# A change to a kernel

A Trainium2 kernel in raw Bass. Each change is traced through the code before it is run; then its result is given, and at the end why.

## The inputs

From the reference program:

~~~python
kernel_name = 'mk_adj_preln_d4_adj_r2_8f47ef'
~~~

The reference program's inputs, by name, type and shape:

~~~text
x: float32 [16, 512, 128]
adj: float32 [512, 512]
L0_gnn_W1: float32 [256, 128]
L0_gnn_b1: float32 [256]
L0_gnn_g1: float32 [256]
L0_gnn_be1: float32 [256]
L0_gnn_W2: float32 [128, 256]
L0_gnn_b2: float32 [128]
L0_gnn_g2: float32 [128]
L0_gnn_be2: float32 [128]
L1_gnn_Wg0: float32 [128, 128]
L1_gnn_bg0: float32 [128]
L1_gnn_Wg1: float32 [128, 128]
L1_gnn_bg1: float32 [128]
L1_gnn_Wih: float32 [4, 512, 128]
L1_gnn_Whh: float32 [4, 512, 128]
L1_gnn_bih: float32 [4, 512]
L1_gnn_bhh: float32 [4, 512]
L2_gnn_alpha_train: float32 [512]
L2_gnn_w: float32 [128, 128]
L2_gnn_d: float32 [128]
L2_gnn_fc_in_w: float32 [128, 128]
L2_gnn_fc_in_b: float32 [128]
L3_gnn_W1: float32 [128, 256]
L3_gnn_W2: float32 [256, 512]
L3_gnn_W3: float32 [512, 128]
~~~

## The kernel

This version passes the check below. Parts that the changes do not touch are left out, as marked.

~~~python
import numpy as np
def graph_stack_kernel(nc, d):
    import concourse.bass as bass
    from concourse import mybir
    from concourse.alu_op_type import AluOpType as ALU
    from contextlib import ExitStack, contextmanager
    from math import comb
    ACT = mybir.ActivationFunctionType
    AX = mybir.AxisListType
    f32, f32r = mybir.dt.float32, mybir.dt.float32r
    P, B, NT, D = d["x"].shape
    N = NT * P
# ... lines 13 to 15 left out
    SKIPS = d["L1_WihT"].shape[1]
    GATES = 4
    EPS = 1e-5
    STEPS = 8
    DT = 1.0 / STEPS
    PAIRS = B // 2
    QUADS = B // 4
    I_, F_, G_, O_ = range(GATES)
    KB = 3
    KI = (STEPS + KB) // KB
    assert KB * KI == STEPS + 1
    rows = {}
# ... lines 28 to 30 left out
        rows[name] = (at, n)
        at += n
    NVEC = at
    assert d["vectors"].shape == (P, NVEC)
    def as_f32(ap):
        return ap.bitcast(f32)
    def products(out, w, m, first, last):
        nc.tensor.matmul(out, w[0], m[0], start=first, stop=False)
        nc.tensor.matmul(out, w[0], m[1], start=False, stop=False)
        return nc.tensor.matmul(out, w[1], m[0], start=False, stop=last)
    with ExitStack() as top:
        def sb(ctx, name, shape, dt=f32, side=None):
            return ctx.enter_context(nc.sbuf_tensor(name, shape, dt, side=side))
        def sb2(ctx, name, shape, side=None):
            return sb(ctx, name + "_hi", shape, f32r, side), sb(ctx, name + "_lo", shape, f32r, side)
        in_stage = []
        windows = [sorted(nc.free_semaphores)[50 * n:50 * (n + 1)] for n in range(3)]
        def sem(ctx, name):
            in_stage.append(nc.alloc_semaphore(name=name, num=windows[0][len(in_stage)]))
            return in_stage[-1]
# ... lines 51 to 57 left out
        bank = [top.enter_context(nc.psum_tensor(f"bank{i}", [P, 512], f32)) for i in range(8)]
        X = sb(top, "X", [P, B, NT, D])
        adj = sb(top, "adj", [P, NT, N])
        ident = sb(top, "ident", [P, P])
        ones = sb(top, "ones", [P, P])
        vec = sb(top, "vec", [P, NVEC])
# ... lines 64 to 70 left out
        alpha_half = sb(top, "alpha_half", [P, NT])
        diag_col = sb(top, "diag_col", [P, NT])
        XN = [sb(top, f"XN{s}", [P, NT, D]) for s in range(2)]
# ... lines 74 to 81 left out
        def wait_apart(eng, semaphore, value):
            eng.wait_ge(semaphore, value)
            for engine, passed in s_passed:
                if engine is eng:
                    eng.sem_inc(passed, 1)
# ... lines 87 to 97 left out
        def ln_stats(dve, ln, q, of=None):
# ... lines 99 to 123 left out
        def ln_apply(act, ln, s, q, of=None):
            of = q if of is None else of
            act.wait_ge(ln.rstd_ready, ln.steps * q + ln.steps)
            wait_apart(act, ln.ready[s], q + 1)
            for t in range(NT):
                last = nc.scalar.activation(XN[s][:, t], X[:, bass.ds(2 * of + s, 1), t].rearrange("p a f -> p (a f)"), ACT.Relu,
                                            bias=shift[:, s, t:t + 1], scale=rstd[:, s, t:t + 1])
            last.then_inc(ln.xn_ready[s], 1)
        def ln_split(eng, ln, s, q, used=None, used_at=None):
            if used is not None:
                eng.wait_ge(used, used_at)
            wait_apart(eng, ln.xn_ready[s], q + 1)
            eng.tensor_copy(HN[s][0][:], XN[s][:]).then_inc(ln.hi_ready[s], 1)
            eng.wait_ge(ln.hi_ready[s], q + 1)
            eng.tensor_tensor(HN[s][1][:], XN[s][:], as_f32(HN[s][0][:]), ALU.subtract).then_inc(ln.ready[s], 1)
# ... lines 139 to 146 left out
        def ln_first_split(dve, ln):
            for s in range(2):
                ln_split(dve, ln, s, 0)
        def ln_taken(eng, ln, applied=1):
# ... lines 151 to 158 left out
        def ln_split_all(pool, ln, used, per=1):
# ... lines 160 to 176 left out
        wT = sb(lstm, "wT", [P, D])
        fc_n = sb(lstm, "fc_n", [P, D])
        WihT_at = nc.sbuf_base
        WihT = sb2(lstm, "WihT", [P, SKIPS, GATES * D])
        WhhT = sb2(lstm, "WhhT", [P, SKIPS - 1, GATES * D])
        wih_raw = nc.alloc_sbuf_tensor_at("Wih_raw", [P, SKIPS, GATES * D], f32, offset=WihT_at + 4 * SKIPS * GATES * D)
        whh_raw = nc.alloc_sbuf_tensor_at("Whh_raw", [P, SKIPS - 1, GATES * D], f32,
                                          offset=WihT_at + 4 * (3 * SKIPS - 1) * GATES * D)
        l1 = lstm.enter_context(ExitStack())
        AT_at = nc.sbuf_base
        AT = sb2(l1, "AT", [P, NT, N])
        AT_raw = nc.alloc_sbuf_tensor_at("AT_raw", [P, NT, N], f32, offset=AT_at + 4 * NT * N)
# ... lines 189 to 192 left out
        l0 = l1.enter_context(ExitStack())
        W1T = sb2(l0, "W1T", [P, C1 * P])
        W2T = sb(l0, "W2T", [P, C1, D])
# ... lines 196 to 201 stand in the diff
        bn_scale = sb(l0, "bn_scale", [P, C1 + 1])
        bn_shift = sb(l0, "bn_shift", [P, C1 + 1])
        l0a = l0.enter_context(ExitStack())
        AhT = sb2(l0a, "AhT", [P, NT, N])
        with stage() as c:
# ... lines 207 to 219 left out
            s_x = [sem(c, f"x_loaded_{k}") for k in range(QUADS + 1)]
# ... lines 221 to 226 stand in the diff
            s_row = sem(c, "row_sums_ready")
# ... lines 228 to 249 left out
            block = c.enter_context(nc.Block())
            @block.sync
            def _(sp):
                def load_x(k, b, n):
                    sp.dma_start(X[:, b:b + n], d["x"][:, b:b + n]).then_inc(s_x[k], 16)
                for t in range(NT):
# ... lines 256 to 261 stand in the diff
                for q in range(1, QUADS):
                    load_x(1 + q, 4 * q, 4)
                sp.dma_start(AT_raw[:], d["adjT"]).then_inc(s_lw, 16)
                sp.dma_start(wih_raw[:], d["L1_WihT"]).then_inc(s_lw, 16)
                sp.dma_start(whh_raw[:], d["L1_WhhT"][:, 1:SKIPS]).then_inc(s_lw, 16)
                sp.dma_start(adj[:], d["adj"]).then_inc(s_lw, 16)
                sp.dma_start(wT[:], d["L2_wT"]).then_inc(s_lw, 16)
                sp.dma_start(fc_n[:], d["L2_fc"]).then_inc(s_lw, 16)
                sp.wait_ge(s_lw, 96)
            @block.gpsimd
            def _(pool):
# ... lines 273 to 360 left out
            def _(act):
# ... lines 362 to 381 left out
                ln_apply(act, ln, 0, 0)
                ln_apply(act, ln, 1, 0)
# ... lines 384 to 389 stand in the diff
                def h1(q, s):
                    b = 2 * q + s
                    for h in range(C1):
                        wait_apart(act, s_w1, C1 * b + h + 1)
                        out = H1[:, h, bass.ds(b, 1)].rearrange("p a n -> p (a n)")
                        nc.scalar.activation(out, bank[2 + 2 * s + h][:], ACT.Identity, bias=col("b1", h)).then_inc(s_h1, 1)
# ... lines 396 to 419 left out
            def _(dve):
# ... lines 421 to 478 left out
                for t in range(NT):
                    nc.vector.tensor_scalar(bias_g0[:, t], bank[7][:, 0:D], rowsum[:, t:t + 1], None, ALU.mult)
                nc.vector.tensor_scalar(bias_g1[:], bank[6][:], col("bg1"), None, ALU.mult)
                dve.wait_ge(s_x[3], 16)
# ... lines 483 to 488 stand in the diff
            s_std = sem(c, "bn1_std_ready")
            s_sc = sem(c, "bn1_scale_ready")
            s_y = sem(c, "bn1_applied")
# ... lines 492 to 500 stand in the diff
                act.wait_ge(s_mv, 1)
                nc.scalar.activation(bn_std[:, 0:C1], bn[:, 0:C1, 1], ACT.Sqrt, bias=eps_col[:]).then_inc(s_std, 1)
                act.wait_ge(s_sc, 4)
                def bn1(b):
                    if b >= 4:
                        act.wait_ge(s_w2, b - 3)
                    for h in range(C1):
                        nc.scalar.activation(Y1[b % 4][:, h], H1[:, h, b], ACT.Relu,
                                             bias=bn_shift[:, h:h + 1], scale=bn_scale[:, h:h + 1]).then_inc(s_y, 1)
                for b in range(B):
                    bn1(b)
# ... lines 512 to 521 stand in the diff
                    last = nc.vector.bn_aggr(bn[:, h], st1[:, h].rearrange("p b k -> p (b k)"))
# ... lines 523 to 540 left out
            def _(pe):
                for b in range(B):
                    if b >= 4:
                        pe.wait_ge(s_o, b - 3)
                    for h in range(C1):
                        pe.wait_ge(s_y, C1 * b + h + 1)
                        last = nc.tensor.matmul(bank[b % 4][:], W2T[:, h], Y1[b % 4][:, h], start=(h == 0), stop=(h == C1 - 1))
                    last.then_inc(s_w2, 1)
        with stage() as c:
            Y2 = [sb(c, f"Y2_{s}", [P, N]) for s in range(4)]
            s_mv = sem(c, "bn2_mv_ready")
            s_std = sem(c, "bn2_std_ready")
            s_sc = sem(c, "bn2_scale_ready")
# ... lines 554 to 559 stand in the diff
            def _(act):
                act.wait_ge(s_mv, 1)
                nc.scalar.activation(bn_std[:, C1:C1 + 1], bn[:, C1, 1:2], ACT.Sqrt, bias=eps_col[:]).then_inc(s_std, 1)
                act.wait_ge(s_sc, 4)
# ... lines 564 to 582 stand in the diff
                        pe.wait_ge(s_x, b + 1)
                        for t in range(NT):
                            last = nc.tensor.transpose(bank[s][:, t * P:(t + 1) * P], Y2[s][:, t * P:(t + 1) * P], ident[:])
                        last.then_inc(s_t, 1)
            @block.vector
            def _(dve):
# ... lines 589 to 593 left out
                nc.vector.tensor_tensor(bn_scale[:, C1:C1 + 1], bn_rstd[:, C1:C1 + 1], col("g2"), ALU.mult).then_inc(s_sc, 1)
                dve.wait_ge(s_sc, 2)
                nc.vector.tensor_tensor(bn_shift[:, C1:C1 + 1], bn[:, C1, 0:1], bn_scale[:, C1:C1 + 1], ALU.mult).then_inc(s_sc, 1)
                dve.wait_ge(s_sc, 3)
                nc.vector.tensor_tensor(bn_shift[:, C1:C1 + 1], col("be2"), bn_shift[:, C1:C1 + 1], ALU.subtract).then_inc(s_sc, 1)
                def add(i):
# ... lines 600 to 626 stand in the diff
            AG2 = [sb2(c, f"AG2_{s}", [P, N]) for s in range(2)]
            T2 = [sb(c, f"T2_{s}", [P, N]) for s in range(2)]
# ... lines 629 to 644 left out
            s_H = sem(c, "l1_H_ready")
            block = c.enter_context(nc.Block())
            @block.tensor
            def _(pe):
# ... lines 649 to 684 left out
            def _(act):
# ... lines 686 to 698 left out
                def pair(q, first, left):
# ... lines 700 to 713 left out
                    if left >= 2:
# ... lines 715 to 723 stand in the diff
                ln_apply(act, ln, 0, 1)
# ... lines 725 to 730 left out
                H_out(PAIRS - 1, 1)
# ... lines 732 to 755 stand in the diff
                    dve.wait_ge(s_a1hi, 2 * q + s + 1)
                    nc.vector.tensor_tensor(AG[s][1][:], bank[s][:], as_f32(AG[s][0][:]), ALU.subtract).then_inc(s_a1lo, 1)
# ... lines 758 to 809 left out
        class Span:
# ... lines 811 to 826 left out
            def done(self, i, t):
                return self.steps0 + self.p * i + t
# ... lines 829 to 836 left out
        def prior(w, i, n):
# ... lines 838 to 841 left out
# ... lines 842 to 854 stand in the diff
            return C[:, STEPS - i, 0:2]
        H_EARLY = 4
        def fill_bank(i):
            return bank[5 if i % 2 == 0 else 1]
        with stage() as c:
# ... lines 860 to 868 stand in the diff
            s_scaled = sem(c, "F_and_R_scaled")
# ... lines 870 to 881 stand in the diff
# ... lines 882 to 888 left out
            block = c.enter_context(nc.Block())
# ... lines 890 to 896 left out
            def _(pool):
                def split_x(w, i, t, s):
                    n = w.done(i, t)
                    hi, lo = (w.view(part) for part in slot(w, i, t, s))
                    x = w.columns(H, i, t, s)
                    if t == 0 and w.before:
                        last = (2 * i + s + 1) * w.CB // w.before.CB - 1
                        for stream in range(2):
                            group = last if last % 2 == stream else last - 1
                            if group >= 0:
                                pool.wait_ge(s_hf[stream], w.before.done(group // 2, w.before.p - 1) + 1)
                    if n >= SLOTS:
                        pool.wait_ge(s_mm[s], summed[n - SLOTS])
                    nc.gpsimd.tensor_copy(hi, x).then_inc(s_xhi[s], 1)
                    pool.wait_ge(s_xhi[s], n + 1)
                    nc.gpsimd.tensor_tensor(lo, x, as_f32(hi), ALU.subtract).then_inc(s_x[s], 1)
# ... lines 913 to 930 left out
                def beside_p3(k):
                    if k == 0:
                        pool.wait_ge(s_Q, STEPS + 1)
                    if k < KB:
# ... lines 935 to 951 stand in the diff
                        pe.wait_ge(s_Q, i)
                    nc.tensor.matmul(out[:, 0:D], fc_n[:], Q(i), start=True, stop=True)
                    last = nc.tensor.matmul(out[:, D:2 * D], fcb_all[:], Q(i), start=True, stop=True)
                    if i == 0:
                        last = nc.tensor.matmul(out[:, 2 * D:3 * D], wTd[:], wT[:], start=True, stop=True)
# ... lines 957 to 972 stand in the diff
                        x = slot(w, i, t, s)
# ... lines 974 to 979 stand in the diff
# ... lines 980 to 983 left out
                            if g == O_ and t == 0 and w.done(i, t) > 0:
                                pe.wait_ge(s_hf[s], w.done(i, t))
# ... lines 986 to 989 left out
                        if t > 0:
                            for g in w.order(t):
                                wh = (WhhT[0][:, w.p - 2, g * P:(g + 1) * P], WhhT[1][:, w.p - 2, g * P:(g + 1) * P])
                                products(bank[4 * s + g][:, 0:w.CC], wh, (hs[s][0][:, 0:w.CC], hs[s][1][:, 0:w.CC]),
# ... lines 994 to 1001 stand in the diff
                for b in range(H_EARLY):
# ... lines 1003 to 1005 left out
            def _(act):
# ... lines 1007 to 1029 left out
            def _(dve):
# ... lines 1031 to 1055 left out
                def turn(w, i):
                    for n, (t, s) in enumerate(w.steps):
# ... lines 1058 to 1066 left out
                        else:
# ... lines 1068 to 1101 stand in the diff
        lstm.close()
        P2T_at = nc.sbuf_base
        P2T = sb2(l2, "P2T", [P, NT, N])
# ... lines 1105 to 1111 left out
        for name, shape in (("W1s", [P, H3A * P]), ("W2s", [P, H3A, H3B * P]), ("W3s", [P, H3B, D])):
            hi, at = placed(name + "_hi", shape, at)
            W_raw.append(placed(name + "_raw", shape, at, f32)[0])
            lo, at = placed(name + "_lo", shape, at)
# ... lines 1116 to 1118 left out
        P3T = sb2(l2, "P3T", [P, NT, N])
        U1 = [tuple(nc.alloc_sbuf_tensor_at(f"U1_{s}_{part}", [P, N], f32r, offset=chain_at + (2 * s + n) * 4 * N)
                    for n, part in enumerate(("hi", "lo"))) for s in range(2)]
        Ms = sb2(l2, "Ms", [P, KB, KI, D])
# ... lines 1123 to 1144 stand in the diff
            s_sq = sem(c, "l3_adj_squared")
# ... lines 1146 to 1160 left out
            s_z1 = sem(c, "l2_z1_lo_ready")
# ... lines 1162 to 1174 stand in the diff
                sp.dma_start(W_raw[1][:], d["L3_W2"]).then_inc(s_w3, 16)
                sp.dma_start(W_raw[2][:], d["L3_W3"]).then_inc(s_w3, 16)
                sp.wait_ge(s_adj, 16)
                sp.wait_ge(s_w3, 48)
            @block.tensor
            def _(pe):
                def h_turn(b):
                    pe.wait_ge(s_hx, b - H_EARLY + 1)
# ... lines 1183 to 1204 stand in the diff
                        last = nc.tensor.transpose(bank[3 * s][:, t * P:(t + 1) * P], XN[s][:, t], ident[:])
                    last.then_inc(s_y, 1)
                    aggregate(bank[3 * s + 1][:], HN[s], PT).then_inc(s_y, 1)
                    aggregate(bank[3 * s + 2][:], HN[s], P2T).then_inc(s_y, 1)
# ... lines 1209 to 1231 left out
                def quad(g, more):
# ... lines 1233 to 1238 left out
                    if more:
# ... lines 1240 to 1245 stand in the diff
                            pe.wait_ge(s_t1, NT * g + t - 1)
# ... lines 1247 to 1252 left out
                    for t in range(NT):
                        if t >= 2:
# ... lines 1255 to 1269 stand in the diff
                quad(QUADS - 1, False)
            @block.scalar
            def _(act):
                def y_hi(q, s):
                    for k in range(KB):
                        act.wait_ge(s_y, KB * (2 * q + s) + k + 1)
# ... lines 1276 to 1285 left out
                def quad(g, more):
# ... lines 1287 to 1307 left out
                    if not more:
# ... lines 1309 to 1311 left out
                        for raw, (hi, lo) in zip(W_raw, W_split):
                            nc.scalar.activation(hi[:], raw[:], ACT.Copy).then_inc(s_w3hi, 1)
                    if more:
# ... lines 1315 to 1331 stand in the diff
                    quad(g, True)
                quad(QUADS - 1, False)
            @block.gpsimd
            def _(pool):
# ... lines 1336 to 1339 left out
                def quad(g, more):
                    for h in range(2):
# ... lines 1342 to 1345 left out
                        else:
                            pool.wait_ge(s_y, KB * B)
                            for t in range(NT):
                                nc.gpsimd.tensor_copy(WqT[0][:, t], adj[:, t]).then_inc(s_Thi, 1)
                                pool.wait_ge(s_Thi, t + 1)
# ... lines 1351 to 1359 stand in the diff
                with pool.Fori(0, QUADS - 1) as g:
# ... lines 1361 to 1367 left out
            def _(dve):
# ... lines 1369 to 1384 left out
                def quad(g, more):
# ... lines 1386 to 1415 left out
                    for t in range(NT):
                        dve.wait_ge(s_r2, NT * g + t + 1)
                        nc.vector.tensor_tensor(X[:, bass.ds(4 * g, 4), t], bank[6 + t % 2][:].rearrange("p (b f) -> p b f", b=4),
                                                WF[:, 0, :, t], ALU.add).then_inc(s_xo, 1)
                def add_x(b):
# ... lines 1421 to 1452 stand in the diff
                dve.sem_inc(s_we, 2)
                dve.sem_inc(s_xo, 2)
# ... lines 1455 to 1457 left out
                ln_first_stats(dve, ln)
# ... lines 1459 to 1467 stand in the diff
                ln_stats(dve, ln, 1)
# ... lines 1469 to 1481 left out
        with stage() as c:
# ... lines 1483 to 1653 left out
            def _(pool):
                ln_split_all(pool, ln, s_u1)
# ... lines 1656 to 1717 left out
            def _(sp):
                with sp.Fori(0, QUADS) as g:
                    for t in range(NT):
                        sp.wait_ge(s_fo, 1 + NT * g + t + 1)
                        sp.dma_start(d["out"][:, t, bass.ds(4 * g, 4)], X[:, bass.ds(4 * g, 4), t]).then_inc(s_out, 16)
                sp.wait_ge(s_out, 16 * NT * QUADS)
def laid_out(v):
    P = 128
    def tiles(a):
        return a.reshape(-1, P, a.shape[1]).transpose(1, 0, 2)
    B, N, D = v["x"].shape
# ... lines 1729 to 1731 left out
    return {
        "x": v["x"].reshape(B, N // P, P, D).transpose(2, 0, 1, 3),
        "adj": tiles(v["adj"]),
# ... lines 1735 to 1738 left out
        "L1_Wg": np.stack([v["L1_gnn_Wg0"], v["L1_gnn_Wg1"]], axis=1),
# ... lines 1740 to 1745 stand in the diff
        "L3_W2": tiles(v["L3_gnn_W2"]),
        "L3_W3": tiles(v["L3_gnn_W3"]),
    }
def kernel(**inputs):
# ... lines 1750 to 1753 left out
    B, N, D = inputs["x"].shape
# ... lines 1755 to 1763 left out
~~~

## The check

Each version is built for the chip and then run in the instruction-level simulator with its race detector on. The run must end, and the outputs must be finite and agree with the reference within bounds. A version can fail by a data race, a semaphore race, a deadlock, NaN or inf, wrong values, a read of memory that it has not written, or a refusal by the build. The simulator fills memory that was never written with NaN and refuses most reads of bytes that still belong to an earlier tile. The race detector takes semaphore waits and drains, with what follows from them, as order. Queue order serves between TensorE's matmuls and transposes, except in the row-tile case below; on another engine it does not order a compute instruction's write after an earlier compute instruction's read, whatever the distance. It also counts as data races, when nothing orders them, two engines on one PSUM bank and 32-partition quadrant, reads included; two matmuls from different row tiles of one tiling mode into one bank and quadrant; and two Pool instructions in which different Q7 cores both read or both write the same 16 partitions, the cores being counted from each operand's start partition. A wait on an engine's compute instruction covers its earlier compute instructions. Most reads of SBUF or PSUM bytes last written under another tensor's name are refused, padding included.

## Change 1, to the kernel above

~~~diff
--- before.py
+++ after.py
@@ -196,6 +196,7 @@
         H1 = sb(l0, "H1", [P, C1, B, N])
         st1 = sb(l0, "st1", [P, C1, B, 6])
         st2 = sb(l0, "st2", [P, B, 6])
+        alpha_all = sb(l0, "alpha_all", [P, N])
         bn = sb(l0, "bn", [P, C1 + 1, 2])
         bn_std = sb(l0, "bn_std", [P, C1 + 1])
         bn_rstd = sb(l0, "bn_rstd", [P, C1 + 1])
@@ -221,6 +222,7 @@
             s_vec = sem(c, "vectors_loaded")
             s_w1n = sem(c, "W1_loaded")
             s_w = sem(c, "small_weights_loaded")
+            s_al = sem(c, "alpha_rows_loaded")
             s_lw = sem(c, "later_matrices_loaded")
             s_const = sem(c, "constants_set")
             s_off = sem(c, "diagonal_removed")
@@ -256,6 +258,7 @@
                     sp.dma_start(As[:, t], d["adj"][:, t]).then_inc(s_A[t], 16)
                 load_x(0, 0, 2)
                 load_x(1, 2, 2)
+                sp.dma_start(alpha_all[:], d["L2_alpha"].partition_broadcast(P)).then_inc(s_al, 16)
                 sp.dma_start(W2T[:], d["L0_W2T"]).then_inc(s_w, 16)
                 sp.dma_start(wgn[:], d["L1_Wg"]).then_inc(s_w, 16)
                 sp.dma_start(bg0_row[:], d["L1_bg0"]).then_inc(s_w, 16)
@@ -384,6 +387,11 @@
                 act.wait_ge(s_w, 48)
                 nc.scalar.activation(Wg0[:, 0], wgn[:, 0], ACT.Copy).then_inc(s_whi, 1)
                 nc.scalar.activation(Wg1[0][:], wgn[:, 1], ACT.Copy).then_inc(s_whi, 1)
+                act.wait_ge(s_vec, 16)
+                a = rows["alpha"][0]
+                nc.scalar.activation(alpha_half[:], vec[:, a:a + NT], ACT.Sigmoid)
+                act.wait_ge(s_al, 16)
+                nc.scalar.activation(alpha_all[:], alpha_all[:], ACT.Sigmoid)
                 def agg_hi(q, s):
                     act.wait_ge(s_agg, 2 * q + s + 1)
                     nc.scalar.activation(AG[s][0][:], bank[s][:], ACT.Copy).then_inc(s_ahi, 1)
@@ -483,6 +491,13 @@
                 dve.wait_ge(s_x[4], 16)
                 all_pairs(dve, pair)
         l0a.close()
+        l2 = top.enter_context(ExitStack())
+        Z1 = sb2(l2, "Z1", [P, 4, NT, D], side="right")
+        Z1_at = nc.sbuf_top
+        Pn = adj
+        PTf = nc.alloc_sbuf_tensor_at("P_transposed", [P, NT, N], f32, offset=Z1_at)
+        P2f = nc.alloc_sbuf_tensor_at("P_squared_transposed", [P, NT, N], f32, offset=Z1_at + 4 * NT * N)
+        P3f = PTf
         with stage() as c:
             Y1 = [sb(c, f"Y1_{s}", [P, C1, N]) for s in range(4)]
             s_mv = sem(c, "bn1_mv_ready")
@@ -492,9 +507,8 @@
             s_w2 = sem(c, "w2_done")
             s_o = sem(c, "out2_ready")
             s_jhi = sem(c, "matrix_hi_ready")
-            jobs = [(AT_raw[:, u], AT[0][:, u], AT[1][:, u]) for u in range(NT)]
-            jobs += [(wih_raw[:, k], WihT[0][:, k], WihT[1][:, k]) for k in range(SKIPS)]
-            jobs += [(whh_raw[:, k], WhhT[0][:, k], WhhT[1][:, k]) for k in range(SKIPS - 1)]
+            s_P = sem(c, "diffusion_matrix_parts_ready")
+            Pdiag = XN[0]
             block = c.enter_context(nc.Block())
             @block.scalar
             def _(act):
@@ -512,10 +526,26 @@
             @block.gpsimd
             def _(pool):
                 pool.wait_ge(s_sc, 4)
-                for k, (raw, hi, lo) in enumerate(jobs):
-                    nc.gpsimd.tensor_copy(hi, raw).then_inc(s_jhi, 1)
-                    pool.wait_ge(s_jhi, k + 1)
-                    nc.gpsimd.tensor_tensor(lo, raw, as_f32(hi), ALU.subtract)
+                nc.gpsimd.tensor_scalar(alpha_half[:], alpha_half[:], 0.5 * DT, None, ALU.mult).then_inc(s_P, 1)
+                nc.gpsimd.tensor_scalar(alpha_all[:], alpha_all[:], 0.5 * DT, None, ALU.mult).then_inc(s_P, 1)
+                pool.wait_ge(s_P, 2)
+                nc.gpsimd.tensor_scalar(diag_col[:], alpha_half[:], -1.0, 1.0 - DT, ALU.mult, ALU.add).then_inc(s_P, 1)
+                for t in range(NT):
+                    nc.gpsimd.tensor_scalar(Pn[:, t], adj[:, t], alpha_half[:, t:t + 1], None, ALU.mult).then_inc(s_P, 1)
+                for t in range(NT):
+                    nc.gpsimd.tensor_tensor(PTf[:, t], AT_raw[:, t], alpha_all[:], ALU.mult).then_inc(s_P, 1)
+                pool.wait_ge(s_P, 3)
+                for t in range(NT):
+                    nc.gpsimd.tensor_scalar(Pdiag[:, t], ident[:], diag_col[:, t:t + 1], None, ALU.mult).then_inc(s_P, 1)
+                for t in range(NT):
+                    pool.wait_ge(s_P, 3 + 2 * NT + t + 1)
+                    for part in (Pn, PTf):
+                        blk = part[:, t, t * P:(t + 1) * P]
+                        nc.gpsimd.tensor_tensor(blk, blk, Pdiag[:, t], ALU.add)
+                for u in range(NT):
+                    nc.gpsimd.tensor_copy(AT[0][:, u], AT_raw[:, u]).then_inc(s_jhi, 1)
+                    pool.wait_ge(s_jhi, u + 1)
+                    nc.gpsimd.tensor_tensor(AT[1][:, u], AT_raw[:, u], as_f32(AT[0][:, u]), ALU.subtract)
             @block.vector
             def _(dve):
                 for h in range(C1):
@@ -554,6 +584,7 @@
             s_y = sem(c, "bn2_applied")
             s_t = sem(c, "bn2_transposed")
             s_x = sem(c, "l0_x_added")
+            s_pow = sem(c, "P_squared_tile_done")
             ln = LN(c, "first_l1")
             block = c.enter_context(nc.Block())
             @block.scalar
@@ -564,19 +595,36 @@
                 def normed(i):
                     for s in range(4):
                         b = 4 * i + s
-                        wait_apart(act, s_t, b + 1)
-                        nc.scalar.activation(Y2[s][:], H1[:, 0, bass.ds(b, 1)].rearrange("p a n -> p (a n)"), ACT.Identity,
+                        act.wait_ge(s_t, b + 1)
+                        nc.scalar.activation(Y2[s][:], H1[:, 0, b], ACT.Identity,
                                              bias=bn_shift[:, C1:C1 + 1], scale=bn_scale[:, C1:C1 + 1]).then_inc(s_y, 1)
-                with act.Fori(0, QUADS - 1) as i:
-                    normed(i)
+                def power_out(u):
+                    act.wait_ge(s_pow, u + 1)
+                    nc.scalar.activation(P2f[:, u], bank[4 + u][:], ACT.Copy)
+                normed(0)
+                power_out(0)
                 ln_std(act, ln, 0)
-                normed(QUADS - 1)
+                normed(1)
+                power_out(1)
                 ln_apply(act, ln, 0, 0)
                 ln_apply(act, ln, 1, 0)
+                normed(2)
+                power_out(2)
+                normed(3)
+                power_out(3)
+            @block.gpsimd
+            def _(pool):
+                ln_split(pool, ln, 0, 0)
+                ln_split(pool, ln, 1, 0)
             @block.tensor
             def _(pe):
+                def power_tile(u):
+                    for k in range(NT):
+                        last = nc.tensor.matmul(bank[4 + u][:], Pn[:, k, u * P:(u + 1) * P], PTf[:, k], start=(k == 0), stop=(k == NT - 1))
+                    last.then_inc(s_pow, 1)
                 pe.sem_inc(s_t, 4)
-                with pe.Fori(0, QUADS) as i:
+                for i in range(QUADS):
+                    power_tile(i)
                     for s in range(4):
                         b = 4 * i + s
                         pe.wait_ge(s_y, b + 1)
@@ -600,27 +648,22 @@
                     for s in range(4):
                         b = 4 * i + s
                         dve.wait_ge(s_t, 4 + b + 1)
-                        xb = X[:, bass.ds(b, 1)].rearrange("p a t f -> p (a t f)")
+                        xb = X[:, b].rearrange("p t f -> p (t f)")
                         nc.vector.tensor_tensor(xb, bank[s][:], xb, ALU.add).then_inc(s_x, 1)
                 add(0)
                 dve.wait_ge(s_x, 4 + 2)
                 ln_first_stats(dve, ln)
-                add(1)
                 ln_rstd(dve, ln, 0)
-                with dve.Fori(0, QUADS - 2) as i:
-                    add(i + 2)
-                ln_first_split(dve, ln)
+                for i in range(1, QUADS):
+                    add(i)
         l0.close()
-        l2 = top.enter_context(ExitStack())
         H = sb(l2, "H", [P, B, N], side="right")
-        Z1 = sb2(l2, "Z1", [P, 4, NT, D], side="right")
-        Pn = adj
-        Pns = tuple(part[:].rearrange("p a t f -> p a (t f)") for part in Z1)
+        PT = sb2(l2, "PT", [P, NT, N], side="right")
+        PT_at = nc.sbuf_top
+        first_x = sb2(l2, "lstm_x_first", [P, N], side="right")
         with stage() as c:
-            Pdiag = sb(c, "Pdiag", [P, NT, P])
-            s_alpha = sem(c, "alpha_ready")
-            s_Pn = sem(c, "P_rows_ready")
-            s_Pnhi = sem(c, "Pn_hi_ready")
+            s_jhi = sem(c, "later_matrix_hi_ready")
+            s_fx = sem(c, "first_lstm_x_hi_ready")
             AG = [sb2(c, f"AG1_{s}", [P, N]) for s in range(2)]
             T1 = [sb(c, f"T1_{s}", [P, NT, D]) for s in range(2)]
             G1 = [sb2(c, f"G1_{s}", [P, NT, D]) for s in range(2)]
@@ -715,9 +758,6 @@
                         ln_apply(act, ln, 1, q + 2)
                     if left:
                         agg1_hi(q + 1, 1)
-                    if left == 2:
-                        a = rows["alpha"][0]
-                        nc.scalar.activation(alpha_half[:], vec[:, a:a + NT], ACT.Sigmoid).then_inc(s_alpha, 1)
                 act.sem_inc(s_H, 2)
                 ln_taken(act, ln)
                 ln_std(act, ln, 1)
@@ -732,24 +772,17 @@
             @block.gpsimd
             def _(pool):
                 ln_split_all(pool, ln, s_a1)
-                pool.wait_ge(s_alpha, 1)
-                nc.gpsimd.tensor_scalar(alpha_half[:], alpha_half[:], 0.5 * DT, None, ALU.mult).then_inc(s_alpha, 1)
-                pool.wait_ge(s_alpha, 2)
-                nc.gpsimd.tensor_scalar(diag_col[:], alpha_half[:], -1.0, 1.0 - DT, ALU.mult, ALU.add).then_inc(s_alpha, 1)
-                pool.wait_ge(s_alpha, 3)
-                for t in range(NT):
-                    nc.gpsimd.tensor_scalar(Pn[:, t], adj[:, t], alpha_half[:, t:t + 1], None, ALU.mult).then_inc(s_Pn, 1)
-                    nc.gpsimd.tensor_scalar(Pdiag[:, t], ident[:], diag_col[:, t:t + 1], None, ALU.mult).then_inc(s_Pn, 1)
-                for t in range(NT):
-                    blk = Pn[:, t, t * P:(t + 1) * P]
-                    pool.wait_ge(s_Pn, 2 * t + 2)
-                    nc.gpsimd.tensor_tensor(blk, blk, Pdiag[:, t], ALU.add).then_inc(s_Pn, 1)
-                for t in range(NT):
-                    pool.wait_ge(s_Pn, 2 * NT + t + 1)
-                    nc.gpsimd.tensor_copy(Pns[0][:, t], Pn[:, t]).then_inc(s_Pnhi, 1)
-                for t in range(NT):
-                    pool.wait_ge(s_Pnhi, t + 1)
-                    nc.gpsimd.tensor_tensor(Pns[1][:, t], Pn[:, t], as_f32(Pns[0][:, t]), ALU.subtract)
+                pool.wait_ge(s_H, 2 + 1)
+                nc.gpsimd.tensor_copy(first_x[0][:], H[:, 0]).then_inc(s_fx, 1)
+                jobs = [(wih_raw[:, k], WihT[0][:, k], WihT[1][:, k]) for k in range(SKIPS)]
+                jobs += [(whh_raw[:, k], WhhT[0][:, k], WhhT[1][:, k]) for k in range(SKIPS - 1)]
+                jobs += [(PTf[:, u], PT[0][:, u], PT[1][:, u]) for u in range(NT)]
+                for k, (raw, hi, lo) in enumerate(jobs):
+                    nc.gpsimd.tensor_copy(hi, raw).then_inc(s_jhi, 1)
+                    pool.wait_ge(s_jhi, k + 1)
+                    nc.gpsimd.tensor_tensor(lo, raw, as_f32(hi), ALU.subtract)
+                pool.wait_ge(s_fx, 1)
+                nc.gpsimd.tensor_tensor(first_x[1][:], H[:, 0], as_f32(first_x[0][:]), ALU.subtract)
             @block.vector
             def _(dve):
                 def agg1_lo(q, s):
@@ -842,13 +875,11 @@
             return (w.before, w.before.ITERS - 1, *w.before.steps[-1]) if w.before else None
         turns = [(w, i) for w in spans for i in range(w.ITERS)]
         l1.close()
-        PT = sb2(l2, "PT", [P, NT, N], side="right")
-        PT_at = nc.sbuf_top
         chain = sb(l2, "chain", [P, (STEPS + 1) * 3 * D], side="right")
         chain_at = nc.sbuf_top
         C = chain[:].rearrange("p (j c d) -> p j c d", c=3, d=D)
         p1 = sb(l2, "p1", [P, NT], side="right")
-        p1s = sb(l2, "p1s", [P, NT, 2], f32r, side="right")
+        p2 = sb(l2, "p2", [P, NT], side="right")
         def Q(i):
             return ident[:] if i == 0 else C[:, STEPS + 1 - i, 2]
         def F_and_R(i):
@@ -860,9 +891,6 @@
             d_col = sb(c, "d_col", [P, 1])
             wTd = sb(c, "wTd", [P, D])
             fcb_all = sb(c, "fcb_all", [P, P])
-            s_PT = sem(c, "P_transposed")
-            s_PThi = sem(c, "PT_hi_ready")
-            s_PTlo = sem(c, "PT_lo_ready")
             s_wts = sem(c, "l2_w_columns_ready")
             s_chain = sem(c, "Q_step_multiplied")
             s_Q = sem(c, "Q_step_copied")
@@ -870,12 +898,14 @@
             s_qt = sem(c, "Q_multiples_ready")
             s_mp = sem(c, "M_sums_ready")
             s_p1 = sem(c, "p1_ready")
+            s_p2 = sem(c, "p2_summed")
+            s_p2c = sem(c, "p2_ready")
             gate_g = [sb(c, f"lstm_gate_g_{s}", [P, N]) for s in range(2)]
             cell = [sb(c, f"lstm_cell_{s}", [P, N]) for s in range(2)]
             th = [sb(c, f"lstm_tanh_{s}", [P, N]) for s in range(2)]
             hs = [sb2(c, f"lstm_hs_{s}", [P, N]) for s in range(2)]
             SLOTS = 3
-            xs = [[sb2(c, f"lstm_x{k}_{s}", [P, N]) for k in range(SLOTS)] for s in range(2)]
+            xs = [[first_x if (k, s) == (0, 0) else sb2(c, f"lstm_x{k}_{s}", [P, N]) for k in range(SLOTS)] for s in range(2)]
             s_xhi = [sem(c, f"lstm_x_hi_ready_{s}") for s in range(2)]
             s_x = [sem(c, f"lstm_x_split_{s}") for s in range(2)]
             s_mm = [sem(c, f"lstm_gate_summed_{s}") for s in range(2)]
@@ -935,17 +965,16 @@
                         scaled(k)
                     elif k < KB + 2 * STEPS:
                         (sums if (k - KB) % 2 else multiples)((k - KB) // 2)
+                pool.sem_inc(s_xhi[0], 1)
+                pool.sem_inc(s_x[0], 1)
                 for w, i in turns:
                     for n, (t, s) in enumerate(w.steps):
-                        split_x(w, i, t, s)
+                        if (w.done(i, t), s) != (0, 0):
+                            split_x(w, i, t, s)
                         if w.p == 3:
                             beside_p3(len(w.steps) * i + n)
             @block.tensor
             def _(pe):
-                def transpose_P(u):
-                    for t in range(NT):
-                        last = nc.tensor.transpose(bank[1 + 4 * (u % 2)][:, t * P:(t + 1) * P], Pn[:, t, u * P:(u + 1) * P], ident[:])
-                    last.then_inc(s_PT, 1)
                 def chain_step(i):
                     out = fill_bank(i)
                     if i > 0:
@@ -957,16 +986,20 @@
                     elif i < STEPS:
                         last = nc.tensor.matmul(out[:, 2 * D:3 * D], Q(i), Q(1), start=True, stop=True)
                     last.then_inc(s_chain, 1)
+                def p2_sums():
+                    pe.wait_ge(s_p1, 1)
+                    for t in range(NT):
+                        for m in range(NT):
+                            last = nc.tensor.matmul(bank[1][:, t:t + 1], PTf[:, m, t * P:(t + 1) * P], p1[:, m:m + 1],
+                                                    start=(m == 0), stop=(m == NT - 1))
+                    last.then_inc(s_p2, 1)
                 def beside_p1(k):
-                    if k < 2:
-                        pe.wait_ge(s_PTlo, k + 1)
-                        transpose_P(2 + k)
-                    elif k == 4:
-                        pe.wait_ge(s_PTlo, NT)
+                    if k == 1:
                         pe.wait_ge(s_wts, 2)
-                        chain_step(0)
-                    elif 5 <= k <= 4 + STEPS:
-                        chain_step(k - 4)
+                    if 1 <= k <= 1 + STEPS:
+                        chain_step(k - 1)
+                    if k == 5 + STEPS:
+                        p2_sums()
                 def turn(w, i):
                     for n, (t, s) in enumerate(w.steps):
                         last_order = w.before.order(-1) if i == 0 and t == 0 and w.before else w.order(t - 1)
@@ -974,6 +1007,7 @@
                         pe.wait_ge(s_x[s], w.done(i, t) + 1)
                         if w.p == 2 and i == 0 and t == 1:
                             pe.wait_ge(s_Q, STEPS + 1)
+                            pe.wait_ge(s_p2c, 1)
                         for g in w.order(t):
                             if g in (I_, F_) and w.done(i, t) > 0:
                                 pe.wait_ge(s_cell[s], w.done(i, t))
@@ -994,8 +1028,6 @@
                                          False, True).then_inc(s_mm[s], 1)
                         if w.p == 1:
                             beside_p1(2 * i + n)
-                transpose_P(0)
-                transpose_P(1)
                 for w, i in turns:
                     turn(w, i)
                 pe.wait_ge(s_hf[0], spans[-1].done(spans[-1].ITERS - 1, SKIPS - 1) + 1)
@@ -1068,34 +1100,22 @@
                             new_h(*step_before)
                             split_h(*step_before)
                             new_cell(w, i, t, s)
-                def split_PT(u):
-                    dve.wait_ge(s_PT, u + 1)
-                    nc.vector.tensor_copy(PT[0][:, u], bank[1 + 4 * (u % 2)][:]).then_inc(s_PThi, 1)
-                    dve.wait_ge(s_PThi, u + 1)
-                    nc.vector.tensor_tensor(PT[1][:, u], bank[1 + 4 * (u % 2)][:], as_f32(PT[0][:, u]), ALU.subtract).then_inc(s_PTlo, 1)
                 def chain_copy(i):
                     dve.wait_ge(s_chain, i + 1)
                     n = 3 if i < STEPS else 2
                     nc.vector.tensor_copy(C[:, STEPS - i, 0:n].rearrange("p c d -> p (c d)"), fill_bank(i)[:, 0:n * D]).then_inc(s_Q, 1)
                 def beside_p1(k):
-                    if k < 2:
-                        split_PT(2 + k)
-                    elif k == 3:
-                        dve.wait_ge(s_wts, 1)
-                        nc.vector.tensor_scalar(wTd[:], wT[:], d_col[:], DT, ALU.mult, ALU.mult).then_inc(s_wts, 1)
-                    elif 4 <= k <= 4 + STEPS:
-                        chain_copy(k - 4)
-                    elif k == 5 + STEPS:
+                    if 1 <= k <= 1 + STEPS:
+                        chain_copy(k - 1)
+                    elif k == 3 + STEPS:
                         nc.vector.tensor_reduce(p1[:], Pn[:], AX.X, ALU.add).then_inc(s_p1, 1)
                     elif k == 6 + STEPS:
-                        dve.wait_ge(s_p1, 1)
-                        nc.vector.tensor_copy(p1s[:, :, 0], p1[:]).then_inc(s_p1, 1)
-                        dve.wait_ge(s_p1, 2)
-                        nc.vector.tensor_tensor(p1s[:, :, 1], p1[:], as_f32(p1s[:, :, 0]), ALU.subtract)
+                        dve.wait_ge(s_p2, 1)
+                        nc.vector.tensor_copy(p2[:], bank[1][:, 0:NT]).then_inc(s_p2c, 1)
                 nc.vector.tensor_scalar(fcb_all[:], ones[:], col("fcb"), None, ALU.mult)
                 nc.vector.tensor_scalar(d_col[:], col("d"), 0.0, 1.0, ALU.max, ALU.min).then_inc(s_wts, 1)
-                split_PT(0)
-                split_PT(1)
+                dve.wait_ge(s_wts, 1)
+                nc.vector.tensor_scalar(wTd[:], wT[:], d_col[:], DT, ALU.mult, ALU.mult).then_inc(s_wts, 1)
                 for w, i in turns:
                     turn(w, i)
                 new_h(*prior(spans[-1], spans[-1].ITERS, 0))
@@ -1123,22 +1143,23 @@
         bias_w = sb(l2, "bias_w", [P, NT, KI, D])
         M_and_R = C.rearrange("p (o k) c d -> p k o c d", k=KB)
         with stage() as c:
-            Y = [[sb2(c, f"Y{k}_0", [P, N]) for k in range(KB)],
+            Y = [[first_x if k == 0 else sb2(c, f"Y{k}_0", [P, N]) for k in range(KB)],
                  [tuple(nc.alloc_sbuf_tensor_at(f"Y{k}_1_{part}", [P, N], f32r, offset=chain_at + (2 * k + n) * 4 * N)
                    for n, part in enumerate(("hi", "lo"))) for k in range(KB)]]
             WF = H[:, 0:KI * 4].rearrange("p (i j) (t f) -> p i j t f", i=KI, t=NT)
             Z = sb2(c, "Z", [P, 4, NT, D])
-            p2 = sb(c, "p2", [P, NT])
-            p2pair = sb(c, "p2pair", [P, NT, 2])
             ln = LN(c, "l2")
             s_ht = sem(c, "l1_h_transposed")
             s_hx = sem(c, "l1_x_added")
-            s_pow = sem(c, "P_power_tile_done")
-            s_powhi = sem(c, "P_power_hi_ready")
-            s_powlo = sem(c, "P_power_lo_ready")
-            s_p2 = sem(c, "p2_done")
+            s_pow = sem(c, "P_cubed_tile_done")
+            s_pow3 = sem(c, "P_cubed_tile_copied")
+            s_p2hi = sem(c, "P_squared_hi_ready")
+            s_p2lo = sem(c, "P_squared_lo_ready")
+            s_p3hi = sem(c, "P_cubed_hi_ready")
+            s_p3lo = sem(c, "P_cubed_lo_ready")
             s_b = sem(c, "bias_parts_ready")
             s_mhi = sem(c, "M_hi_ready")
+            s_mlo = sem(c, "M_lo_ready")
             s_adj = sem(c, "adj_loaded_again")
             s_w3 = sem(c, "l3_weights_loaded")
             s_w3hi = sem(c, "l3_weights_hi_ready")
@@ -1162,13 +1183,11 @@
             s_r2 = sem(c, "l2_second_round_done")
             s_xo = sem(c, "l2_x_ready")
             block = c.enter_context(nc.Block())
-            POW_BANKS = (4, 5, 6)
             def h_bank(b):
                 return bank[b % H_EARLY]
-            def power(n):
-                return (P2T, n) if n < NT else (P3T, n - NT)
             @block.sync
             def _(sp):
+                sp.wait_ge(s_pow, NT)
                 sp.dma_start(adj[:], d["adjT"]).then_inc(s_adj, 16)
                 sp.wait_ge(s_y, KB * B)
                 sp.dma_start(W_raw[0][:], d["L3_W1"]).then_inc(s_w3, 16)
@@ -1183,22 +1202,10 @@
                     for t in range(NT):
                         last = nc.tensor.transpose(h_bank(b)[:, t * P:(t + 1) * P], H[:, b, t * P:(t + 1) * P], ident[:])
                     last.then_inc(s_ht, 1)
-                def power_tile(n):
-                    if n >= len(POW_BANKS):
-                        pe.wait_ge(s_powlo, max(NT if n >= NT else 0, n - len(POW_BANKS) + 1))
-                    rhs = PT if n < NT else P2T
-                    u = n % NT
+                def cube_tile(u):
                     for k in range(NT):
-                        last = products(bank[POW_BANKS[n % len(POW_BANKS)]][:], (Pns[0][:, k, u * P:(u + 1) * P], Pns[1][:, k, u * P:(u + 1) * P]),
-                                        (rhs[0][:, k], rhs[1][:, k]), k == 0, k == NT - 1)
+                        last = nc.tensor.matmul(bank[4 + u][:], Pn[:, k, u * P:(u + 1) * P], P2f[:, k], start=(k == 0), stop=(k == NT - 1))
                     last.then_inc(s_pow, 1)
-                def p2_sums():
-                    for t in range(NT):
-                        for m in range(NT):
-                            for part in range(2):
-                                last = nc.tensor.matmul(bank[7][:, 2 * t:2 * t + 2], PT[part][:, m, t * P:(t + 1) * P], p1s[:, m],
-                                                        start=(m == 0 and part == 0), stop=(m == NT - 1 and part == 1))
-                    last.then_inc(s_p2, 1)
                 def y(q, s):
                     pe.wait_ge(ln.ready[s], q + 2)
                     for t in range(NT):
@@ -1240,6 +1247,7 @@
                         y(2 * g + 2, 0)
                     else:
                         first_u1(0)
+                    pe.wait_ge(s_p3lo, NT)
                     pe.wait_ge(s_z, 4 * g + 4)
                     for t in range(NT):
                         if t >= 2:
@@ -1255,15 +1263,14 @@
                             pe.wait_ge(s_xo, NT * g + t + 1)
                         apply_cube(t, Z1).then_inc(s_r2, 1)
                 pe.sem_inc(s_ht, H_EARLY)
-                for n in range(2 * NT):
-                    if n == NT:
-                        p2_sums()
-                    power_tile(n)
-                    for b in range(H_EARLY + 2 * n, min(H_EARLY + 2 * n + 2, B)):
+                for u in range(NT):
+                    cube_tile(u)
+                    for b in range(H_EARLY + 3 * u, H_EARLY + 3 * u + 3):
                         h_turn(b)
                 pe.wait_ge(s_hx, B)
+                pe.wait_ge(s_p2lo, NT)
                 y(0, 0)
-                pe.wait_ge(s_powlo, 2 * NT)
+                pe.wait_ge(s_pow3, NT)
                 y(0, 1)
                 with pe.Fori(0, QUADS - 1) as g:
                     quad(g, True)
@@ -1315,17 +1322,19 @@
                         y_hi(q + 2, 1)
                         ln_apply(act, ln, 1, q + 3)
                 nc.scalar.activation(Ms[0][:], M_and_R[:, :, :, 0], ACT.Copy).then_inc(s_mhi, 1)
+                for u in range(NT):
+                    nc.scalar.activation(P2T[0][:, u], P2f[:, u], ACT.Copy).then_inc(s_p2hi, 1)
                 ln_std(act, ln, 0)
-                for n in range(2 * NT):
-                    act.wait_ge(s_pow, n + 1)
-                    m, u = power(n)
-                    nc.scalar.activation(m[0][:, u], bank[POW_BANKS[n % len(POW_BANKS)]][:], ACT.Copy).then_inc(s_powhi, 1)
-                    if n < 2:
-                        ln_apply(act, ln, n, 0)
+                for u in range(NT):
+                    if u < 2:
+                        ln_apply(act, ln, u, 0)
+                    act.wait_ge(s_pow, u + 1)
+                    nc.scalar.activation(P3f[:, u], bank[4 + u][:], ACT.Copy).then_inc(s_pow3, 1)
                 ln_std(act, ln, 1)
                 y_hi(0, 0)
                 ln_apply(act, ln, 0, 1)
-                act.wait_ge(s_b, 6)
+                act.wait_ge(s_mlo, 1)
+                act.wait_ge(s_b, 3)
                 y_hi(0, 1)
                 ln_apply(act, ln, 1, 1)
                 with act.Fori(0, QUADS - 1) as g:
@@ -1351,9 +1360,20 @@
                                 nc.gpsimd.tensor_tensor(WqT[1][:, t], adj[:, t], as_f32(WqT[0][:, t]), ALU.subtract).then_inc(s_Tlo, 1)
                         residual(g, 2 * h)
                         residual(g, 2 * h + 1)
-                ln_split(pool, ln, 0, 0)
+                for u in range(NT):
+                    if u == NT // 2:
+                        ln_split(pool, ln, 0, 0)
+                    pool.wait_ge(s_p2hi, u + 1)
+                    nc.gpsimd.tensor_tensor(P2T[1][:, u], P2f[:, u], as_f32(P2T[0][:, u]), ALU.subtract).then_inc(s_p2lo, 1)
                 ln_split(pool, ln, 1, 0)
+                pool.wait_ge(s_mhi, 1)
+                nc.gpsimd.tensor_tensor(Ms[1][:], M_and_R[:, :, :, 0], as_f32(Ms[0][:]), ALU.subtract).then_inc(s_mlo, 1)
                 ln_split(pool, ln, 0, 1, s_y, KB)
+                for u in range(NT):
+                    pool.wait_ge(s_pow3, u + 1)
+                    nc.gpsimd.tensor_copy(P3T[0][:, u], P3f[:, u]).then_inc(s_p3hi, 1)
+                    pool.wait_ge(s_p3hi, u + 1)
+                    nc.gpsimd.tensor_tensor(P3T[1][:, u], P3f[:, u], as_f32(P3T[0][:, u]), ALU.subtract).then_inc(s_p3lo, 1)
                 pool.wait_ge(s_adj, 16)
                 for t in range(NT):
                     nc.gpsimd.tensor_tensor(adj[:, t], adj[:, t], adj[:, t], ALU.mult).then_inc(s_sq, 1)
@@ -1421,32 +1441,19 @@
                     dve.wait_ge(s_ht, b + 1)
                     xb = X[:, b].rearrange("p t f -> p (t f)")
                     nc.vector.tensor_tensor(xb, h_bank(b)[:], xb, ALU.add).then_inc(s_hx, 1)
-                def power_lo(n):
-                    dve.wait_ge(s_powhi, n + 1)
-                    m, u = power(n)
-                    nc.vector.tensor_tensor(m[1][:, u], bank[POW_BANKS[n % len(POW_BANKS)]][:], as_f32(m[0][:, u]), ALU.subtract).then_inc(s_powlo, 1)
                 def bias_parts(n):
-                    if n == NT - 1:
-                        dve.wait_ge(s_mhi, 1)
-                        nc.vector.tensor_tensor(Ms[1][:], M_and_R[:, :, :, 0], as_f32(Ms[0][:]), ALU.subtract).then_inc(s_b, 1)
-                    if n == NT:
-                        dve.wait_ge(s_p2, 1)
-                        nc.vector.tensor_copy(p2pair[:].rearrange("p t a -> p (t a)"), bank[7][:, 0:2 * NT]).then_inc(s_b, 1)
-                        dve.wait_ge(s_b, 2)
-                        nc.vector.tensor_tensor(p2[:], p2pair[:, :, 0], p2pair[:, :, 1], ALU.add).then_inc(s_b, 1)
-                    if n == NT + 1:
-                        dve.wait_ge(s_b, 3)
+                    if n == 1:
                         for t in range(NT):
                             last = nc.vector.tensor_scalar(bias_w[:, t], M_and_R[:, 2, :, 1], p2[:, t:t + 1], None, ALU.mult)
                         last.then_inc(s_b, 1)
-                    if n == NT + 2:
-                        dve.wait_ge(s_b, 4)
+                    if n == 2:
+                        dve.wait_ge(s_b, 1)
                         for t in range(NT):
                             last = nc.vector.scalar_tensor_tensor(out=bias_w[:, t], in0=M_and_R[:, 1, :, 1], scalar=p1[:, t:t + 1],
                                                                   in1=bias_w[:, t], op0=ALU.mult, op1=ALU.add)
                         last.then_inc(s_b, 1)
-                    if n == NT + 3:
-                        dve.wait_ge(s_b, 5)
+                    if n == 3:
+                        dve.wait_ge(s_b, 2)
                         for t in range(NT):
                             last = nc.vector.tensor_tensor(bias_w[:, t], bias_w[:, t], M_and_R[:, 0, :, 1], ALU.add)
                         last.then_inc(s_b, 1)
@@ -1459,9 +1466,8 @@
                 add_x(2)
                 add_x(3)
                 ln_rstd(dve, ln, 0)
-                for n in range(2 * NT):
-                    power_lo(n)
-                    for b in range(H_EARLY + 2 * n, min(H_EARLY + 2 * n + 2, B)):
+                for n in range(NT):
+                    for b in range(H_EARLY + 3 * n, H_EARLY + 3 * n + 3):
                         add_x(b)
                     bias_parts(n)
                 dve.wait_ge(s_hx, B)
@@ -1740,6 +1746,7 @@
         "L1_bg0": v["L1_gnn_bg0"].reshape(1, -1),
         "L1_WihT": v["L1_gnn_Wih"].transpose(2, 0, 1),
         "L1_WhhT": v["L1_gnn_Whh"].transpose(2, 0, 1),
+        "L2_alpha": v["L2_gnn_alpha_train"],
         "L2_wT": v["L2_gnn_w"].T,
         "L2_fc": v["L2_gnn_fc_in_w"],
         "L3_W1": v["L3_gnn_W1"],
~~~

### Trace

1. Hunks in order.
   - `alpha_all` [P,N] in `l0`; `s_al`; a broadcast DMA.
   - Stage 1 ACT: two Sigmoids.
   - `l2` opened early, `Z1` on the right; `PTf`, `P2f`, `P3f` laid over `Z1`.
   - bn1 Pool: builds `Pn`, `PTf` and the AT split, with `s_P` and `Pdiag = XN[0]`.
   - bn2: P squared in banks 4-7 with `s_pow`; loops unrolled; first split on Pool.
   - l1: `PT` and `first_x` on the right; Pool does the weight jobs, PT and `first_x`.
   - LSTM: transposes removed, chain earlier, `p2_sums` in bank 1 with `s_p2`/`s_p2c`, `xs[0][0] = first_x`.
   - l2: cube in banks 4-7, P2/P3 splits, `s_mlo`, bias counts, adj DMA behind `s_pow`.
   - Host: `L2_alpha`.

2. Shapes. `s_x[4]` with QUADS+1 entries suggests QUADS=4, B=16, PAIRS=8; one bank holds N=512; NT=4, D=128. `bank[2+2*s+h]` gives C1=2.

3. Alpha rows. The DMA fills `alpha_all`, `act.wait_ge(s_al, 16)` precedes the in-place Sigmoid, and `s_vec` precedes the read of `vec`. Pool reads both in the next stage, after the Block ends. `rows["alpha"]` fills NT columns of 128, so alpha has N elements.

4. bn1 Pool counts.
   - `s_P` is 2 after the scalings, and `wait_ge(s_P, 2)` guards them. diag_col makes 3, Pn 4..7, PTf 8..11, Pdiag 12..15.
   - `wait_ge(s_P, 3)` guards `diag_col`. The diagonal loop waits 12, 13, 14, 15, so Pdiag, Pn and PTf tile t are complete.
   - Could `AT[1][:, u]`, which lies on `AT_raw`, overwrite a source that PTf still reads? The wait of 15 covers every PTf product, so no.
   - The transpose scales columns by `alpha_all`, and the diagonal element is the same in both matrices.
   - `XN[0]` is idle in the printed bn1 code and rewritten after the Block.

5. Bytes behind `Z1_at`. Z1 is a pair of 4*4*128*4 = 8192 bytes, 16384 in all. PTf takes the first 8192 and P2f the second, so neither leaves the pair. Each is written under its own name before reading. `P3f` is the same tensor as PTf.

6. Space in bn1, roughly in bytes:
   - X 32768, adj 8192, XN 4096, HN 8192, constants about 1600.
   - lstm tensors 29696, AT 16384, small l1 tensors about 6000.
   - l0 about 72000 with alpha_all, Z1 16384, Y1 16384.
   - The sum is near 212000. The Trainium skill's SBUF page puts the usable size at about 208 KiB (212992) per partition. Hidden tensors leave this an estimate. The printed l1 tensors add to about 190 KiB with PT and first_x.

7. bn2.
   - `power_tile(u)` forms sum_k Pn[k,u]^T PTf[k], a tile of P squared transposed. Banks 4..7 are distinct, and the transposes use 0..3. ACT reads bank 4+u after `s_pow` u+1. Each group starts with its own start flag in its own bank, as the PSUM page wants.
   - Is there a cycle? ACT `normed(0)` needs s_t 1..4, given by `pe.sem_inc(s_t, 4)`. PE does tile 0 and transposes 0..3; DVE does add(0) and stats. ACT does power_out(0) and ln_std; DVE does rstd and add(1). `normed(1)` needs s_t 8, reached by transposes 0..3. The last, b=15, needs 16 and has it after b=11. No cycle.
   - Pool's `ln_split` waits on `xn_ready` from ACT, and `HN` has no other printed user in this stage.

8. l1 Pool. `wait_ge(s_H, 3)` needs `act.sem_inc(s_H, 2)` plus the first H output. It comes after all splits, and only ACT lines are seen to feed it. Does a raw matrix vanish before its hi? Each job copies hi, waits k+1, then writes lo elementwise over raw. PT lo lies apart from PTf, so PTf survives.

9. LSTM prefill. `sem_inc(s_xhi[0], 1)` and `sem_inc(s_x[0], 1)` replace split n=0, stream 0. Split n=1 waits s_xhi[0] for 2, matching 1+1. PE's first wait needs 1 and the data predates the Block. Slot 0 is rewritten at n=3 behind `summed[0]`. Span p=1 takes full 512-column groups, so group 0 is `H[:, 0]`; the body of `columns` is left out.

10. LSTM chain.
    - PE runs chain_step(0..8) at k=1..9, and DVE copies at the same k. Step i waits s_Q i, supplied at k=i, the same spacing as before. `s_wts` 2 comes from DVE ahead of all turns and also covers `fcb_all`.
    - Could `p2_sums` meet the read of bank 1 by chain_copy(7) at k=8? It waits `s_p1`, incremented by a DVE instruction at k=11, which covers that read.
    - DVE k=14 waits `s_p2` from PE k=13. The old code also reached k=14.
    - Bank 1 is stream 0's F gate, first needed at p=2, t=1, behind `wait_ge(s_p2c, 1)`.
    - Its four one-column groups run in sequence, and clearing bits leaves finished columns alone. The product is P times p1.

11. l2 stage start. `cube_tile` reads Pn and P2f; `sp.wait_ge(s_pow, NT)` holds the adj overwrite. h_turn/add_x run over 4..6, 7..9, 10..12, 13..15, exactly to B. y(0,0) uses banks 0-2 behind s_hx 16 and s_p2lo 4; y(0,1) uses 3-5 behind s_pow3 4, so the ACT copies of 4..7 are finished.

12. Chain bytes under `Y*_1`. Readers are Ms hi (ACT), Ms lo (Pool) and bias_w (DVE). ACT waits s_mlo 1 and s_b 3 before `y_hi(0, 1)`; bias_parts gives 1, 2, 3 at n=1..3. All three readers are covered. `p2` and `p1` come from the previous stage.

13. Pool order: P2 lo 0,1; split(0,0); P2 lo 2,3; split(1,0); Ms lo; split(0,1) after s_y 3; P3 splits; adj squares. PE y(0,0) needs only the earlier items, and ACT ln_apply(0,1) needs y_hi(0,0) and DVE rstd(1). No cycle. PE waits s_p3lo 4 before the cube is applied.

14. Does a Z1 write hit P3f or P2f still being read? Z1 follows the first round, which follows s_p3lo, and Pool's reads of P2f and P3f precede that count. `first_x` as `Y[0][0]` is written after a Block end.

15. Semaphores in l2: 14 named before `s_sq`, then 19 lines, plus LN. Some hidden lines may make lists, yet 50 looks sufficient.

16. Weighing. No fault is met in the printed lines. The riskiest new access is `p2_sums` in bank 1 inside the LSTM, closed by `pe.wait_ge(s_p1, 1)` and `pe.wait_ge(s_p2c, 1)`. Residual risk lies in space, hidden counts and the body of `columns`. The forecast is a pass.

Verdict before the run: it passes the check (chance of passing: 79 in 100).

### Result

The version failed with a data race.

~~~text
RaceCondition: Single-core race (core 0)
READ(Ms_lo) without proper synchronization with prior op WRITE(Ms_lo) which is Pool instruction #349, but this READ is only synchronized with Pool instructions through #348.
Prior Instruction I-7687 :  PL TensorTensor wait:S[M_hi_ready]>=1 out=[dt.float32r@Ms_lo_set:[[1152, 128], [1, 1152]]] in=[dt.float32@chain_set:[[3456, 128], [384, 3], [1152, 3], [1, 128]], dt.float32@Ms_hi_set:[[1152, 128], [1, 1152]]] op=AluOpType.subtract  update:S[M_lo_ready]++1
Current Instruction I-6452 :  PE Matmult out=[dt.float32@bank6_set:[[512, 128], [1, 384]]] in=[dt.float32r@Ms_lo_set:[[1152, 128], [1, 384]], dt.float32r@lstm_x_first_hi_set:[[512, 128], [1, 128]]] start_tensor_calc=False stop_tensor_calc=False tile_size=(128, 128) tile_position=(0, 0) 
~~~

## Trying a fix

PE Matmult I-6452 reads `Ms_lo` (384 = KI * D columns) against `lstm_x_first_hi`, which is `Y[0][0][0]`, and writes bank 6. The prior write is Pool TensorTensor I-7687, Pool instruction #349, which raises `M_lo_ready`; PE is ordered only through #348. The change moved the `Ms[1]` subtract from DVE, where later DVE work likely covered it for PE, to Pool, and gave `s_mlo` one printed waiter: ACT, before `y_hi(0, 1)`. Stream 0's multiplication by M needs only `y_hi(0, 0)` and its lo, issued before that wait. PE itself needs `s_mlo` 1 before its first quad. One wait before `y(0, 1)` precedes every quad, and also covers `Ms[0]`, since Pool waits `s_mhi`. P2T and P3T already have PE waits, `s_p2lo` and `s_p3lo`.

~~~diff
--- before.py
+++ after.py
@@ -1272,4 +1272,5 @@
                 y(0, 0)
                 pe.wait_ge(s_pow3, NT)
+                pe.wait_ge(s_mlo, 1)
                 y(0, 1)
                 with pe.Fori(0, QUADS - 1) as g:
~~~

PE now takes Pool's increment for the `Ms[1]` write before any quad reads it. No cycle arises: Pool reaches that write after `s_p2hi`, `ln_split` of q = 0 and `s_mhi`, and none of these needs `y(0, 1)`. The count stays at 1, and no space or semaphore is added. What remains is a second fault in the same stage, such as a left-out reader of `bias_w` or of the bytes under `Z1`. Chance of passing: 85 in 100.

The patched version passed the check.

The pass confirms that PE lacked an order after Pool's write; the patched version was not run on a chip. The wait cures this. It gives up the overlap of `y(0, 1)` with that subtract; directly after `y(0, 1)` would also serve. "later DVE work likely covered it" rests on no guess: `pe.wait_ge(s_powlo, 2 * NT)` was printed. What stream 0's multiplication waits for is a guess at left-out lines.

## Why change 1 failed

By the check's rule, a wait on an engine's compute instruction covers its earlier compute instructions. Before the change DVE wrote `Ms[1]` at `n == NT - 1`, ahead of its last `power_lo`, so `pe.wait_ge(s_powlo, 2 * NT)` protected PE's read.

A result on the chip can be wrong too: the Trainium skill's architecture page calls unsynced concurrent access to one memory a real hazard, and a late Pool write would feed stale bytes.

The trace in hindsight. Step 12 is true as far as it goes but stopped short. It listed readers of the chain bytes, quoted the ACT wait before `y_hi(0, 1)` and closed with "All three readers are covered." That settles only the overwrite of `chain` by `Y*_1`. It never asks who reads `Ms[1]` after Pool writes it.

Step 13 placed "Ms lo" in Pool's order, tested for a cycle and named PE's wait for `s_p3lo`, but looked for no wait of PE on "Ms lo". No step noted what the removed `s_powlo` wait had covered. Its replacement, `pe.wait_ge(s_pow3, NT)`, follows ACT's copies, and those follow Ms hi, not Pool's Ms lo.

The diff showed it: `s_mlo` is a new name whose one wait is on ACT, after `y_hi(0, 0)`. PE's wait before `y(0, 0)` and the waits in `y(0, 0)` and `y(0, 1)` reach P2 lo and Pool's splits, all ahead of Ms lo. Step 16 then named a bank 1 access as riskiest, which was not where the failure lay, and its forecast of a pass was wrong. The "about 190 KiB" of step 6 was given without its sum.

To carry over. When a write moves to another engine, list every engine that reads that buffer and trace an ordering path from the new write to each read, for each stream. A wait orders only what comes after it on its engine and what in turn waits for that: here ACT's wait, placed after stream 0's copies, gives stream 0's read no order.
